# A change to a kernel

A Trainium2 kernel in raw Bass. Each change is traced through the code before it is run; then its result is given, and at the end why.

## The inputs

From the reference program:

~~~python
kernel_name = 'mk_decoder_postln_d1_seqx_r4_5dc5e0'
~~~

The reference program's inputs, by name, type and shape:

~~~text
x: float32 [4, 512, 256]
ctx_512: float32 [4, 512, 128]
L0_attn_emb_weight: float32 [32, 16]
L0_attn_qkv_w: float32 [3072, 256]
L0_attn_o_w: float32 [256, 1024]
L0_xattn_Wk: float32 [256, 256]
L0_xattn_bk: float32 [256]
L0_xattn_Wq: float32 [256, 256]
L0_xattn_bq: float32 [256]
L0_xattn_Wv: float32 [256, 256]
L0_xattn_bv: float32 [256]
L0_xattn_Wck: float32 [128, 256]
L0_xattn_bck: float32 [256]
L0_xattn_Wcq: float32 [256, 256]
L0_xattn_bcq: float32 [256]
L0_xattn_Wcv: float32 [128, 256]
L0_xattn_bcv: float32 [256]
L0_xattn_Wp: float32 [256, 256]
L0_xattn_bp: float32 [256]
L0_ffn_W1: float32 [256, 64]
L0_ffn_b1: float32 [64]
L0_ffn_W2: float32 [64, 8]
L0_ffn_b2: float32 [8]
L0_ffn_Wa: float32 [8, 256, 1024]
L0_ffn_Wb: float32 [8, 1024, 256]
~~~

## The kernel

This version passes the check below. Parts that the changes do not touch are left out, as marked.

~~~python
from contextlib import ExitStack
import numpy as np
import concourse.bass as bass
from concourse import mybir
from concourse.alu_op_type import AluOpType as ALU
ACT = mybir.ActivationFunctionType
AX = mybir.AxisListType
F32, F16, I32 = mybir.dt.float32, mybir.dt.float16, mybir.dt.int32
P = 128
B, S, C, CC = 4, 512, 256, 128
NT = S // P
KC = C // P
H1, D1 = 16, 64
PAIRS = H1 // 2
H2, D2 = 16, 16
G2 = 4
GROUPS = H2 // G2
CG = G2 * D2
BUCKETS, MAX_DIST = 32, 128
BAND = 2 * S - P
LINE = 2 * S
# ... lines 22 to 28 left out
WS = 16.0
QS = WS * WS
MAXROW = 256.0
MASK = 2.0 ** 15
SC1 = D1 ** -0.5
SC2 = D2 ** -0.5
DMA = 16
def semaphores(nc, ctx, phase, names):
    return {n: ctx.enter_context(nc.semaphore(f"{phase}_{n}")) for n in names.split()}
class Transposed:
    def __init__(self, nc, ctx, name, banks, x_acc, ident, halves):
        self.sm = semaphores(nc, ctx, name, "pe hi out")
# ... lines 41 to 43 left out
    def tensor(self, pe, ready, first=0, end=B):
        for n, (b, k) in list(enumerate(self.steps))[first * KC:end * KC]:
            if k == 0:
                ready(pe, b)
            bank = self.banks[n % len(self.banks)]
            if n >= len(self.banks):
                pe.wait_ge(self.sm["out"], n + 1 - len(self.banks))
            for t in range(NT):
                o = (b * NT + t) * C + k * P
                mm = pe.transpose(bank[:, t * P:(t + 1) * P], self.x_acc[:, o:o + P], self.ident[:, :])
            mm.then_inc(self.sm["pe"], 1)
    def scalar(self, act, first=0, end=B):
        for n, (b, k) in list(enumerate(self.steps))[first * KC:end * KC]:
            act.wait_ge(self.sm["pe"], n + 1)
            act.activation(self.hi[:, k, b * S:(b + 1) * S], self.banks[n % len(self.banks)][:, :], ACT.Copy
                           ).then_inc(self.sm["hi"], 1)
    def vector(self, dve, first=0, end=B):
        for n, (b, k) in list(enumerate(self.steps))[first * KC:end * KC]:
            bank, xs = self.banks[n % len(self.banks)], slice(b * S, (b + 1) * S)
            dve.wait_ge(self.sm["hi"], n + 1)
            dve.tensor_tensor(self.lo[:, k, xs], bank[:, :], self.hi[:, k, xs], ALU.subtract).then_inc(self.sm["out"], 1)
# ... lines 65 to 68 left out
        self.sm = semaphores(nc, ctx, name, "stats aggr var root inv shift even odd")
# ... lines 70 to 74 left out
        sm, own = self.sm, range(b * NT, (b + 1) * NT)
# ... lines 76 to 88 left out
        sm, own = self.sm, slice(b * NT, (b + 1) * NT)
# ... lines 90 to 111 left out
class Second:
    def __init__(self, nc, ctx, x_acc):
        self.norm = LayerNorm(nc, ctx, "n1", x_acc)
        self.tri_q, self.identm, self.ident16, self.cx, self.held = (
            ctx.enter_context(nc.sbuf_tensor(f"a2_{n}", shape, F16))
# ... lines 117 to 119 left out
        self.whi, self.wlo = (self.held[:, SPARE + i * W2:SPARE + (i + 1) * W2] for i in range(2))
        self.sm = semaphores(nc, ctx, "a2", "pe_self act_self dve_self pe_cross act_cross dve_cross st_self st_cross moved")
        self.wost = ctx.enter_context(nc.sbuf_tensor("a2_wost", [P, PAIRS, C], F32))
# ... lines 123 to 126 left out
        self.braw, self.bias = (ctx.enter_context(nc.sbuf_tensor(f"a2_{n}", [P, 2 * GROUPS], F32)) for n in ("braw", "bias"))
# ... lines 128 to 130 left out
        mm = pe.matmul(out, w, x, start=first and i == 0, stop=last and i == len(steps) - 1)
# ... lines 132 to 161 left out
def attention_1(nc, io, x_acc, xhi, xlo, ident, second, lines32, lines16, far_lines, halves2):
    with ExitStack() as ctx:
        def sb(n, shape, dt=F32):
            return ctx.enter_context(nc.sbuf_tensor(f"a1_{n}", shape, dt))
        def bank(n):
            return ctx.enter_context(nc.psum_tensor(f"a1_{n}", [P, 512], F32))
        sm = semaphores(nc, ctx, "a1", "x0 x1 x2 x3 w0 w1 w2 w3 near0 near1 "
# ... lines 169 to 175 stand in the diff
        natk = second.natk
        wohi, wolo, wost = sb("wohi", [P, PAIRS, C], F16), sb("wolo", [P, PAIRS, C], F16), second.wost
        ones = sb("ones", [P, 1], F16)
        carrier = sb("carrier", [1, 4])
        near = sb("near", [P, H1, REACH])
        rtile = sb("rtile", [P, 3, 2, BAND], F16)
        nat = [sb(f"nat{p}", [P, 4, S], F16) for p in range(2)]
        q1 = [sb(f"q1{c}", [P, 2, S], F16) for c in range(3)]
        k1 = [sb(f"k1{c}", [P, 2, S], F16) for c in range(3)]
        q2 = [sb(f"q2{c}", [ROWS1, 2, S], F16) for c in range(3)]
        k2 = [sb(f"k2{c}", [ROWS1, 2, S], F16) for c in range(3)]
        v = [sb(f"v{c}", [P, NT, P]) for c in range(3)]
        junk = [sb(f"junk{p}", [P, S], F16) for p in range(2)]
        mx = [sb(f"mx{p}", [P, NT, 2], F16) for p in range(2)]
        pt = sb("pt", [P, RING, S])
        ps = [sb(f"ps{h}", [P, S]) for h in range(2)]
        psh = [sb(f"psh{h}", [P, 2, S], F16) for h in range(2)]
        r = [sb(f"r{p}", [P, 2, NT]) for p in range(2)]
        a16 = [sb(f"a16{p}", [P, 2, S], F16) for p in range(2)]
        part = [sb(f"part{i}", [P, C]) for i in range(4)]
# ... lines 196 to 202 stand in the diff
        flat = pt[:, :, :].rearrange("p a s -> p (a s)")
        CUTS, CUT = 8, 2 * W_UNIT
        w_cuts = [(n % KC, slice(n // KC * CUT, (n // KC + 1) * CUT)) for n in range(CUTS)]
        wst = [flat[:, n * CUT:(n + 1) * CUT] for n in range(CUTS)]
        turned = Transposed(nc, ctx, "t1", bank_e, x_acc, ident, (xhi, xlo))
        norm = second.norm
        W2_CUTS = [slice(i * (W2 // 2), (i + 1) * (W2 // 2)) for i in range(2)]
        w2_raw = wost[:, :, :].rearrange("p a c -> p (a c)")[:, 0:W2 // 2]
        craw = wost[:, :, :].rearrange("p a (t c) -> p (a t) c", c=CC)
        bank_br = [*bank_m, bank_a]
        UNITS = PAIRS * B
        SLOTS = UNITS + 4
        LAST = UNITS - 2
        MOVES = 13
        TURN2, CONTEXT2, SELF2, QUERIES2, KEYS2 = (0, 1), 2, 3, 4, 5
        def out_banks(u, qb):
# ... lines 219 to 224 stand in the diff
        def sync(sp):
            def load_toeplitz(u):
                if u >= 3:
                    sp.wait_ge(sm["dve_b"], 8 * (u - 3) + 8)
                sp.dma_start(rtile[:, u % 3, :, :], bass.AP(lines16.tensor, 2 * (u % PAIRS) * LINE, [[1, P], [LINE, 2], [1, BAND]])
                             ).then_inc(sm[f"rt{u % 3}"], DMA)
            def load_near(pair):
                h = slice(2 * pair, 2 * pair + 2)
                sp.dma_start(near[:, h, :], bass.AP(lines32.tensor, 2 * pair * S + NEAR_AT, [[1, P], [S, 2], [1, REACH]])
# ... lines 234 to 237 left out
            def load_w(n):
                k, cut = w_cuts[n]
                sp.dma_start(wst[n], io["qkv_wT"][k * P:(k + 1) * P, cut]).then_inc(sm[f"w{n // KC}"], DMA)
            def store_first(sp):
                sp.wait_ge(second.sm["dve_self"], 1)
                store_self(sp, second, halves2, 0)
                sp.wait_ge(second.sm["dve_cross"], 1)
# ... lines 245 to 273 stand in the diff
                pair, c, n = u % PAIRS, u % 3, nat[u % 2]
                if u >= 3:
                    sp.wait_ge(sm["pe_s"], 8 * (u - 3) + 8)
                sp.dma_start(q2[c][D1 + 2:ROWS1, :, :], bass.AP(far_lines.tensor, 2 * pair * S, [[H1 * S, 2 * NT], [S, 2], [1, S]])
# ... lines 278 to 290 left out
                if u == 0:
                    sp.dma_start(wost[:, :, :], io["o_wT"].rearrange("(h p) c -> p h c", p=P)).then_inc(sm["wo"], DMA)
                if u + 1 < UNITS:
                    load_toeplitz(u + 1)
                if u + 1 < PAIRS:
                    load_near(u + 1)
# ... lines 297 to 303 stand in the diff
                    sp.dma_start(w2_raw, io["w2"][:, W2_CUTS[1]]).then_inc(sm["w2_in"], DMA)
                if u == 12:
                    sp.wait_ge(sm["w2_lo"], 2)
                    sp.dma_start(craw, io["ctx"].rearrange("b (t p) c -> p (b t) c", p=P)).then_inc(sm["ld_ctx"], DMA)
            store_first(sp)
# ... lines 309 to 327 stand in the diff
                        pe.wait_ge(sm["act_rows"], 2 * u - 2)
                    turned.done(pe, u // PAIRS + 1)
                else:
                    pe.wait_ge(sm["dve_a"], 2 * u + 1)
                o, xs = u % PAIRS * W_UNIT + i * P, slice(u // PAIRS * S, (u // PAIRS + 1) * S)
                steps = [(w, x, k) for k in range(KC) for w, x in ((whi, xhi), (wlo, xhi), (whi, xlo))]
                for n, (w, x, k) in enumerate(steps):
# ... lines 335 to 346 left out
            def maximum(u, qb):
                n = nat[u % 2]
                if qb == 0:
                    pe.wait_ge(sm["act_a"], 2 * u + 2)
                    if u == 0:
                        pe.wait_ge(sm["st_ev"], 11)
# ... lines 353 to 357 left out
            def rows(u):
# ... lines 359 to 362 left out
                if u == 0:
                    pe.wait_ge(sm["ld_id16"], DMA)
# ... lines 365 to 367 left out
            def score(u, j):
# ... lines 369 to 378 left out
                pe.matmul(bank_s[h][:, :], k2[c][:, h, ks], q2[c][:, h, ::-1], start=False, stop=True).then_inc(sm["pe_s"], 1)
# ... lines 380 to 389 left out
            def sums(u):
                if u < UNITS - 1:
                    pe.wait_ge(sm["pool_lo"], 2 * u + 2)
                else:
                    pe.wait_ge(sm["dve_lo"], 2)
# ... lines 395 to 405 left out
                mm.then_inc(sm["pe_sum"], 1)
            def project_out(u, qb):
                n = 4 * u + qb
# ... lines 409 to 415 stand in the diff
                elif n > 4 * LAST + 1:
                    pe.wait_ge(sm["dve_e1"], n - 1 - 4 * LAST)
                elif n > 0:
# ... lines 419 to 421 left out
                for n, (i, w) in enumerate(((0, wohi), (0, wolo), (1, wohi))):
                    for h in range(2):
                        hd = slice(h * D1, (h + 1) * D1)
                        mm = pe.matmul(out_banks(u, qb)[h][:, 0:C], a16[u % 2][hd, i, tok], w[hd, u % PAIRS, :], start=n == 0,
# ... lines 426 to 428 left out
            def bridge(e):
                to = bank_br[e % 3]
# ... lines 431 to 434 left out
                else:
                    pe.wait_ge(sm["dve_br"], e - 2)
# ... lines 437 to 441 left out
                elif e == CONTEXT2:
                    pe.wait_ge(sm["ld_ctx"], DMA)
# ... lines 444 to 448 left out
                else:
                    pe.wait_ge(sm["dve_br"], TURN2[1] + 1)
                    at = [QK_AT + c * GROUPS * P if e == SELF2 else CQ_AT + c * C for c in range(KC)]
                    mm = product(pe, to[:, :], [(second.whi[:, o:o + P], second.wlo[:, o:o + P], xhi[:, c, 0:S], xlo[:, c, 0:S])
                                                for c, o in enumerate(at)])
                mm.then_inc(sm["pe_br"], 1)
            for t in range(SLOTS):
                for i in range(NT):
# ... lines 457 to 459 left out
                    if t < UNITS:
                        if i == 1:
                            proj_qk(t, 0)
                        if i == 2:
# ... lines 464 to 471 stand in the diff
                        rows(t - 2)
                    if i == 0 and 0 <= t - 4 < UNITS:
# ... lines 474 to 479 left out
                    if 0 <= u < UNITS:
                        pv(u, (i + 2) % 4)
# ... lines 482 to 488 stand in the diff
                act.activation(whi[:, k, cut], wst[n], ACT.Copy, scale=WS).then_inc(sm["wsa"], 1)
            def split_wo():
                act.wait_ge(sm["wo"], DMA)
                act.activation(wohi[:, :, :], wost[:, :, :], ACT.Copy, scale=WS).then_inc(sm["woa"], 1)
            def split_w2(n):
                act.wait_ge(sm["w2_in"], DMA * (n + 1))
                act.activation(second.whi[:, W2_CUTS[n]], w2_raw, ACT.Copy, scale=WS).then_inc(sm["w2_hi"], 1)
            def bridge(e):
                frm = bank_br[e % 3][:, :]
                act.wait_ge(sm["pe_br"], e + 1)
                if e in TURN2:
                    act.activation(xhi[:, e - TURN2[0], 0:S], frm, ACT.Copy).then_inc(sm["act_br"], 1)
                elif e == CONTEXT2:
                    act.activation(second.chi[:, 0:S], frm, ACT.Copy).then_inc(sm["act_br"], 1)
                else:
# ... lines 504 to 518 stand in the diff
                    act.wait_ge(sm["pe_b"], 8 * u - 8)
                    act.wait_ge(moved[(u - 2) % 3], MOVES * DMA * ((u - 2) // 3 + 1))
                act.activation(nat[u % 2][:, 2 * i, :], bank_a[:, :], ACT.Copy).then_inc(sm["act_a"], 1)
            def store_v(u):
# ... lines 523 to 525 left out
                act.activation(v[u % 3][:, :, :].rearrange("p a b -> p (a b)"), bank_a[:, :], ACT.Copy).then_inc(sm["act_v"], 1)
            def rows(u):
# ... lines 528 to 530 left out
                for h in range(2):
                    act.activation(q2[u % 3][D1:D1 + 2, h, :], bank_a[0:2, :], ACT.Copy
                                   ).then_inc(sm["act_rows"], 1)
            def exponential(u, j):
                n = 8 * u + j
                if n >= RING:
                    w, jw = divmod(n - RING, 8)
# ... lines 538 to 544 stand in the diff
                act.wait_ge(sm["pool_p"], 6 * u + 5 + h)
                if u > 0:
                    act.wait_ge(sm["pe_sum"], u)
                act.activation(psh[h][:, 0, :], ps[h][:, :], ACT.Copy).then_inc(sm["act_ps"], 1)
            def high_o(u):
# ... lines 550 to 553 left out
                act.activation(a16[u % 2][:, 0, :], bank_o[:, :], ACT.Copy, scale=1 / WS).then_inc(sm["act_o"], 1)
            def weigh(u, qb):
# ... lines 556 to 560 left out
                act.activation(part[n % 4][:, :], bank_e[1][:, 0:C], ACT.Identity, scale=r[u % 2][:, 1, qb:qb + 1]
                               ).then_inc(sm["act_x"], 1)
            for t in range(SLOTS):
                for i in range(NT):
# ... lines 565 to 568 left out
                        exponential(u, (i + 3) % 4 * 2)
                    if t < UNITS:
                        if i > 0 and i < 3:
# ... lines 572 to 585 stand in the diff
                    if 0 <= u < UNITS:
# ... lines 587 to 592 stand in the diff
                        split_w2(t // 10)
                    if (t, i) == (34, 0):
                        norm.root(act, 0)
                    if (t, i) == (34, 1):
                        norm.odd(act, 0)
# ... lines 598 to 612 stand in the diff
                                         ).then_inc(sm["w2_lo"], 1)
            def bridge(e):
                frm = bank_br[e % 3][:, :]
                dve.wait_ge(sm["act_br"], e + 1)
                if e in TURN2:
                    k = e - TURN2[0]
                    dve.tensor_tensor(xlo[:, k, 0:S], frm, xhi[:, k, 0:S], ALU.subtract).then_inc(sm["dve_br"], 1)
                elif e == CONTEXT2:
                    dve.tensor_tensor(second.clo[:, 0:S], frm, second.chi[:, 0:S], ALU.subtract).then_inc(sm["dve_br"], 1)
                else:
                    to, o = {SELF2: (second.nat, 0), QUERIES2: (second.natc, GROUPS), KEYS2: (natk, GROUPS + GROUPS // 2)}[e]
                    dve.scalar_tensor_tensor(to[:, 1, :], frm, second.bias[:, o:o + 1], to[:, 0, :], ALU.add, ALU.subtract
                                             ).then_inc(second.sm["dve_self" if e == SELF2 else "dve_cross"], 1)
# ... lines 626 to 637 stand in the diff
                dve.tensor_tensor(n[:, 2 * i + 1, :], bank_a[:, :], n[:, 2 * i, :], ALU.subtract).then_inc(sm["dve_a"], 1)
            def maximum(u, qb):
                if qb == 0 and u > 1:
# ... lines 641 to 649 left out
            def add_bias(u, j):
# ... lines 651 to 655 left out
                dve.tensor_tensor(bank_s[h][:, first:end], bank_s[h][:, first:end],
                                  near[:, u % PAIRS * 2 + h, at:at + end - first], ALU.add).then_inc(sm["dve_s"], 1)
# ... lines 658 to 666 left out
            def add_out(u, qb):
# ... lines 668 to 671 left out
                if u > LAST:
                    dve.wait_ge(sm["dve_e1"], 4 * (u - 1 - LAST) + qb + 1)
                o = (u // PAIRS * NT + qb) * C
                dve.scalar_tensor_tensor(x_acc[:, o:o + C], out_banks(u, qb)[0][:, 0:C], r[u % 2][:, 0, qb:qb + 1], x_acc[:, o:o + C],
                                         ALU.mult, ALU.add).then_inc(sm["dve_x"], 1)
                if u >= LAST:
                    dve.wait_ge(sm["pe_e1"], 4 * u + qb + 1)
                    dve.wait_ge(sm["dve_x"], 4 * u + qb + 1)
                    dve.scalar_tensor_tensor(x_acc[:, o:o + C], out_banks(u, qb)[1][:, 0:C], r[u % 2][:, 1, qb:qb + 1], x_acc[:, o:o + C],
                                             ALU.mult, ALU.add).then_inc(sm["dve_e1"], 1)
            for t in range(SLOTS):
                for i in range(NT):
                    u = t - 2 if i > 0 else t - 3
                    if i == 2 and 0 <= t - 3 < UNITS:
                        low_o(t - 3)
                    if 0 <= u < UNITS:
# ... lines 688 to 701 stand in the diff
                        invert(t - 4)
                    if 0 <= t - 1 < UNITS:
                        maximum(t - 1, i)
# ... lines 705 to 708 left out
                    if t == 11 and i == 1:
                        dve.wait_ge(sm["cst2"], 3 * DMA)
                        dve.tensor_scalar(second.bias[:, :], second.braw[:, :], WS, None, ALU.mult).then_inc(sm["bias"], 1)
# ... lines 712 to 721 left out
        def gpsimd(pool):
            pool.memset(ones[:, :], WS).then_inc(sm["ones"], 1)
# ... lines 724 to 733 left out
            def low_sum(u, h):
                pool.wait_ge(sm["act_ps"], 2 * u + h + 1)
                pool.tensor_tensor(psh[h][:, 1, :], ps[h][:, :], psh[h][:, 0, :], ALU.subtract).then_inc(sm["pool_lo"], 1)
            def add_out(u, qb):
                n = 4 * u + qb
                pool.wait_ge(sm["act_x"], n + 1)
# ... lines 740 to 745 stand in the diff
                    if 0 <= u < LAST:
                        add_out(u, (i + 3) % 4)
                    if i == 3 and 0 <= t - 2 < UNITS:
# ... lines 749 to 760 left out
def attention_2_and_experts(nc, io, x_acc, xhi, xlo, ident, second, halves2, out):
    with ExitStack() as ctx:
        def sb(n, shape, dt=F32):
            return ctx.enter_context(nc.sbuf_tensor(f"a2_{n}", shape, dt))
        def bank(n):
            return ctx.enter_context(nc.psum_tensor(f"a2_{n}", [P, 512], F32))
        def halves(buffer, first, shape):
            return buffer.bitcast(F16)[:, first:first + shape]
        sm = semaphores(nc, ctx, "a2", "pe_f act_f dve_f row pe_b dve_b dve_n pe_rows act_rows pe_s act_s pool_sel pe_o act_o pe_t dve_r "
                                       "dve_y pool_y ld_out vb cst fixed cleared added")
        sm.update(second.sm)
        ps = semaphores(nc, ctx, "post", "pe_y act_y pe_w dve_w stats aggr var root inv scaled pe_x act_x total dve_lo")
# ... lines 773 to 776 left out
        whi, wlo, chi, clo, bias = second.whi, second.wlo, second.chi, second.clo, second.bias
# ... lines 778 to 796 left out
        bank_m, bank_s = ([bank(f"{n}{i}") for i in range(3)] for n in "ms")
        bank_a, bank_o = bank("a"), bank("o")
# ... lines 799 to 816 left out
        HALF = KC * FF
# ... lines 818 to 846 left out
        CUTS = 4
        CUT = 2 * HALF // CUTS
# ... lines 849 to 885 left out
        before = dict(zip(uses[1:], uses))
# ... lines 887 to 892 left out
        def sync(sp):
# ... lines 894 to 929 left out
            for u in range(UNITS_E):
# ... lines 931 to 935 left out
                if u >= 2:
                    sp.wait_ge(ex["lo"], CUTS * (u - 1))
# ... lines 938 to 948 left out
        def tensor(pe):
            def make(n):
                b, part = fill(n)
                to = bank_s[n % 3]
# ... lines 953 to 1099 left out
            def upward(u, f):
                c3, b = u % TOPK, u // TOPK
                if f == 0:
                    pe.wait_ge(ex["lo"], CUTS * u + CUTS // 2)
                    if u % TOPK == 0:
                        pe.wait_ge(ps["dve_lo"], KC * (b + 1))
# ... lines 1106 to 1117 left out
            def downward(u, t, part):
                c3, tok = u % TOPK, slice(t * P, (t + 1) * P)
                if t == 0 and part == 0:
                    pe.wait_ge(ex["lo"], CUTS * u + CUTS)
# ... lines 1122 to 1178 left out
            for slot in SLOTS:
                for n in range(ROUNDS):
# ... lines 1181 to 1197 left out
                    if (slot, n) == (4, 4):
                        pe.wait_ge(ps["dve_lo"], KC * LAST - 1)
                        turn_x(LAST, 0, bank_a)
                    if (slot, n) == (4, 5):
                        pe.wait_ge(ps["dve_lo"], KC * LAST)
                        turn_x(LAST, 1, bank_o)
                    if (slot, n) == (4, 8):
                        pe.wait_ge(ps["dve_lo"], KC * B)
# ... lines 1206 to 1213 left out
        def scalar(act):
# ... lines 1215 to 1217 left out
            def make(n):
                b, part = fill(n)
                frm, xs = bank_s[n % 3], slice(b * S, (b + 1) * S)
# ... lines 1221 to 1223 left out
                elif part < 3:
                    act.activation(xhi[:, part - 1, xs], frm[:, :], ACT.Copy).then_inc(sm["act_f"], 1)
# ... lines 1226 to 1235 left out
            def high_cross(u):
# ... lines 1237 to 1240 left out
                act.activation(natc[:, 0, :], bank_a[:, :], ACT.Identity, bias=bias[:, o:o + 1]).then_inc(sm["act_cross"], 1)
            def rows(u):
# ... lines 1243 to 1245 left out
                act.activation(hr[:, :], bank_a[0:2 * G2, :], ACT.Copy).then_inc(sm["act_rows"], 1)
# ... lines 1247 to 1254 left out
            def out_of_bank(u, x):
# ... lines 1256 to 1258 left out
                act.activation(osb[x][:, :], bank_o[:, :], ACT.Copy).then_inc(sm["act_o"], 1)
            def turned_y(b, c, frm):
# ... lines 1261 to 1267 left out
                act.activation(yts[b][:, c, :], frm[:, :], ACT.Identity, bias=vb[:, c:c + 1]).then_inc(ps["act_y"], 1)
            def root_y(b, count=1):
                own_t = slice(b * NT, (b + count) * NT)
                act.wait_ge(ps["var"], b + count)
                act.activation(pr3[:, 1, own_t], pr3[:, 0, own_t], ACT.Sqrt, scale=0.25).then_inc(ps["root"], count)
            def turned_x(b, c, frm):
                act.wait_ge(ps["pe_x"], KC * b + c + 1)
                act.activation(xhi[:, c, b * S:(b + 1) * S], frm[:, :], ACT.Copy, scale=0.5).then_inc(ps["act_x"], 1)
            def route(r, part, frm):
# ... lines 1277 to 1281 left out
                elif part == 1:
# ... lines 1283 to 1285 left out
                    act.activation(ht[0:RH, 0:n], frm[0:RH, 16:16 + n], ACT.Tanh, bias=b1[:, :]).then_inc(rt["act"], 1)
                else:
                    act.wait_ge(rt["v"], STEPS * r + 2)
                    act.activation(p[0:n, :], frm[0:n, 32:32 + E], ACT.Exp, bias=top[0:n, 1:2]).then_inc(rt["act"], 1)
            def split(u, c):
# ... lines 1291 to 1301 left out
                act.activation(ewhi[c3][:, part], raw[i][:, part], ACT.Copy, scale=WS).then_inc(ex["hi"], 1)
            def gelu(u, f):
# ... lines 1304 to 1308 left out
                act.activation(h[f % 4], up[f % 4][:, :], ACT.Gelu_apprx_tanh, scale=1 / WS).then_inc(ex["act_h"], 1)
            def high(u, f):
                act.wait_ge(ex["act_h"], FT * u + f + 1)
                act.activation(hh[u % 2][:, f, :], h[f % 4], ACT.Copy).then_inc(ex["hh"], 1)
# ... lines 1313 to 1383 left out
        def vector(dve):
            dve.memset(bank_o[:, :], 0.0).then_inc(sm["cleared"], 1)
            dve.memset(ht[RH:RH + 1, :], 1.0).then_inc(rt["one"], 1)
            def make(n):
                b, part = fill(n)
                frm, xs = bank_s[n % 3], slice(b * S, (b + 1) * S)
                if part < 3:
                    hi, lo = (chi[:, xs], clo[:, xs]) if part == 0 else (xhi[:, part - 1, xs], xlo[:, part - 1, xs])
                    dve.wait_ge(sm["act_f"], n + 1)
                    dve.tensor_tensor(lo, frm[:, :], hi, ALU.subtract).then_inc(sm["dve_f"], 1)
            def low_self(u):
                dve.wait_ge(sm["act_self"], u)
                dve.scalar_tensor_tensor(nat[:, 1, :], bank_a[:, :], bias[:, u % GROUPS:u % GROUPS + 1], nat[:, 0, :],
                                         ALU.add, ALU.subtract).then_inc(sm["dve_self"], 1)
            def low_cross(u):
                dve.wait_ge(sm["act_cross"], u - 1)
                o = cross_bias(u)
                dve.scalar_tensor_tensor(natc[:, 1, :], bank_a[:, :], bias[:, o:o + 1], natc[:, 0, :],
                                         ALU.add, ALU.subtract).then_inc(sm["dve_cross"], 1)
            def maximum(u, i):
# ... lines 1404 to 1407 left out
                for h in range(2):
                    j, to = 32 * u + 2 * i + h, h * G2 + pair * 2 + x
# ... lines 1410 to 1412 left out
            def negative(u):
# ... lines 1414 to 1416 left out
                dve.tensor_scalar(mx16[:, :, :], mx[u % 2][:, :, :], -1 / MAXROW, None, ALU.mult).then_inc(sm["dve_n"], 1)
            def weigh(u, x):
# ... lines 1419 to 1424 left out
                dve.tensor_tensor(ys[x][:, :, :], back[:, :, 0:D2], r[x][:, :].unsqueeze(2).to_broadcast([P, NT * G2, D2]),
                                  ALU.mult).then_inc(sm["dve_y"], 1)
            def add_y(b, i, frm):
# ... lines 1428 to 1430 left out
                dve.tensor_tensor(x_acc[:, o:o + 2 * C], frm[:, :], x_acc[:, o:o + 2 * C], ALU.add).then_inc(ps["dve_w"], 1)
# ... lines 1432 to 1450 left out
            def low_x(b, c, frm):
                xs = slice(b * S, (b + 1) * S)
                dve.wait_ge(ps["act_x"], KC * b + c + 1)
                dve.tensor_reduce(totals[:, c, b:b + 1], frm[:, :], AX.X, ALU.add).then_inc(ps["total"], 1)
                dve.scalar_tensor_tensor(xlo[:, c, xs], frm[:, :], 0.5, xhi[:, c, xs], ALU.mult, ALU.subtract
                                         ).then_inc(ps["dve_lo"], 1)
# ... lines 1457 to 1495 left out
            def split_first(c):
# ... lines 1497 to 1502 left out
                dve.tensor_scalar(ewhi[0][:, part], raw[0][:, part], WS, None, ALU.mult).then_inc(ex["first"], 1)
# ... lines 1504 to 1506 left out
            def split(u, c):
                c3, part = u % TOPK, slice(c * CUT, (c + 1) * CUT)
                dve.wait_ge(ex["hi"], CUTS * (u - 1) + c + 1)
                dve.scalar_tensor_tensor(ewlo[c3][:, part], raw[u % 2][:, part], WS, ewhi[c3][:, part], ALU.mult, ALU.subtract
                                         ).then_inc(ex["lo"], 1)
            def low(u, f):
                dve.wait_ge(ex["hh"], FT * u + f + 1)
                dve.tensor_tensor(hl[u % 2][:, f, :], h[f % 4], hh[u % 2][:, f, :], ALU.subtract).then_inc(ex["hl"], 1)
# ... lines 1515 to 1668 left out
def decoder_layer(nc, io, out):
    nc.disable_value_cache = True
    lines32 = nc.dram_tensor("lines32", (H1, S), F32, kind="Internal").ap()
    lines16 = nc.dram_tensor("lines16", (H1, LINE), F16, kind="Internal").ap()
    far_lines = nc.dram_tensor("far_lines", (NT, 2, H1, S), F16, kind="Internal").ap()
    halves2 = nc.dram_tensor("halves2", (B * GROUPS, 2, P, 2 * S), F16, kind="Internal").ap()
    with ExitStack() as ctx:
        x_acc = ctx.enter_context(nc.sbuf_tensor("x_acc", [P, B * NT * C], F32))
        ident = ctx.enter_context(nc.sbuf_tensor("ident", [P, P], F32))
        with ExitStack() as halves:
            xhi = halves.enter_context(nc.sbuf_tensor("xhi", [P, KC, B * S], F16))
            xlo = halves.enter_context(nc.sbuf_tensor("xlo", [P, KC, B * S], F16))
            second = Second(nc, halves, x_acc)
            attention_1(nc, io, x_acc, xhi, xlo, ident, second, lines32, lines16, far_lines, halves2)
            attention_2_and_experts(nc, io, x_acc, xhi, xlo, ident, second, halves2, out)
def bucket_lines():
    offset = np.arange(LINE) - (S - 1)
    half, exact = BUCKETS // 2, BUCKETS // 4
    far = np.abs(offset)
    coeff = (half - exact) / np.log(MAX_DIST / exact)
# ... lines 1689 to 1695 stand in the diff
    blocks = []
    for kb in range(NT):
        first, last = kb * P - (FAR1 - 1), kb * P + P - 1 + FAR1 - 1
        blocks.append(np.where(q < first, hot[:, LINE - 2:LINE - 1], np.where(q > last, hot[:, 0:1], 0)))
    return np.concatenate([rev, hot[:, S // 2:S // 2 + S]] + blocks, 1)
def layouts(inp):
    f = np.float32
    g = {k: np.asarray(v) for k, v in inp.items()}
    io = {"x": g["x"], "ctx": g["ctx_512"], "emb": g["L0_attn_emb_weight"],
          "qkv_wT": g["L0_attn_qkv_w"].reshape(3, PAIRS, P, C).transpose(3, 1, 0, 2).reshape(C, -1), "o_wT": g["L0_attn_o_w"].T}
# ... lines 1706 to 1709 left out
    for kb in range(NT):
# ... lines 1711 to 1729 left out
        io[n] = np.concatenate([m.reshape(2, P // 2, P).transpose(1, 0, 2)] * 2)
# ... lines 1731 to 1746 left out
    io = {k: nc.dram_tensor(f"in_{k}", a.shape, mybir.dt.from_np(a.dtype), kind="ExternalInput").ap()
          for k, a in arrays.items()}
# ... lines 1749 to 1752 left out
~~~

## The check

Each version is built for the chip and then run in the instruction-level simulator with its race detector on. The run must end, and the outputs must be finite and agree with the reference within bounds. A version can fail by a data race, a semaphore race, a deadlock, NaN or inf, wrong values, a read of memory that it has not written, or a refusal by the build. The simulator fills memory that was never written with NaN and refuses most reads of bytes that still belong to an earlier tile.

## Change 1, to the kernel above

~~~diff
--- before.py
+++ after.py
@@ -169,7 +169,7 @@
                                        "rt0 rt1 rt2 ld_id ld_bias st_pe st_ev st_r st_l st_f wo cst wsa wsb woa wob ones "
                                        "pe_a act_a act_v dve_a moved0 moved1 moved2 pe_b dve_b pe_rows act_rows pe_s dve_s act_s pool_p act_ps "
                                        "pool_lo pe_sum dve_r pe_o act_o dve_o pe_e0 pe_e1 dve_x act_x pool_x "
-                                       "cst2 w2_in w2_hi w2_lo ld_ctx bias pe_br act_br dve_br dve_e1 dve_lo ld_id16")
+                                       "emb ld_emb wsp cst2 w2_in w2_hi w2_lo ld_ctx bias pe_br act_br dve_br dve_e1 dve_lo ld_id16")
         moved = [sm[f"moved{c}"] for c in range(3)]
         W_UNIT, RING = 3 * P, 12
         whi, wlo = sb("whi", [P, KC, PAIRS * W_UNIT], F16), second.early.rearrange("p (k w) -> p k w", k=KC)
@@ -196,7 +196,12 @@
         bank_a, bank_o = bank("a"), bank("o")
         bank_s, bank_m, bank_e = ([bank(f"{n}{i}") for i in range(2)] for n in "sme")
         scratch = near[:, :, :].rearrange("p h c -> p (h c)")
-        emb, hot = scratch[0:BUCKETS, 0:H1], scratch[0:BUCKETS, H1:H1 + 7 * S]
+        emb, rest = scratch[0:BUCKETS, 0:H1], scratch[0:BUCKETS, H1:2 * H1]
+        emb16 = scratch[0:BUCKETS, 2 * H1:4 * H1].bitcast(F16).rearrange("p (n h) -> p n h", h=H1)
+        hot = scratch[0:BUCKETS, 4 * H1:4 * H1 + 7 * S // 2].bitcast(F16)
+        bank_l = [*bank_s, *bank_m, *bank_s, bank_m[0]]
+        LINE_PARTS = [(0,), (0,), (0, 1, 2)] + NT * [(0, 1)]
+        OWN_CUTS = 2
         line_r = psh[0][0:H1, :, :].rearrange("p a s -> p (a s)")
         line_near = ps[0][0:H1, :]
         far_st = wost[:, :, :].rearrange("p a c -> p (a c)").bitcast(F16)[0:H1, :].rearrange("p (k i s) -> p k i s", k=NT, i=2)
@@ -219,6 +224,8 @@
             return bank_s if u >= LAST and qb % 2 == 1 else bank_e
         def bridge_at(t, i):
             return {(34, 3): (*TURN2, CONTEXT2), (35, 0): (SELF2,), (35, 1): (QUERIES2,), (35, 2): (KEYS2,)}.get((t, i), ())
+        def turned_at(t, i):
+            return {(0, 3): 1, (2, 0): 2, (3, 0): 3}.get((t, i))
         def near_columns(kb):
             first = S - 1 - (kb * P + P - 1 + FAR1 - 1)
             return max(first, 0), min(first + REACH, S), max(-first, 0)
@@ -245,29 +252,32 @@
                 store_cross(sp, second, halves2, 0, second.natc)
                 sp.wait_ge(second.sm["dve_cross"], 2)
                 store_cross(sp, second, halves2, 1, second.natk)
+            sp.dma_start(emb, io["emb"]).then_inc(sm["ld_emb"], DMA)
+            sp.dma_start(hot, io["buckets"]).then_inc(sm["ld_bias"], DMA)
             sp.dma_start(ident[:, :], io["ident"]).then_inc(sm["ld_id"], DMA)
             load_x(0)
             load_w(0)
             load_w(1)
-            sp.dma_start(emb, io["emb"]).then_inc(sm["ld_bias"], DMA)
-            sp.dma_start(hot, io["buckets"]).then_inc(sm["ld_bias"], DMA)
             for c in range(3):
                 sp.dma_start(k2[c][D1:ROWS1, :, :], io["select1"]).then_inc(sm["cst"], DMA)
             sp.dma_start(second.ident16[:, :], io["ident16"]).then_inc(sm["ld_id16"], DMA)
+            sp.wait_ge(sm["st_ev"], 2)
+            sp.dma_start(lines16, line_r).then_inc(sm["st_r"], DMA)
+            load_w(2)
+            sp.wait_ge(sm["st_ev"], 3)
+            sp.dma_start(lines32, line_near).then_inc(sm["st_l"], DMA)
+            load_w(3)
+            sp.wait_ge(sm["st_r"], DMA)
+            load_toeplitz(0)
             for b in range(1, B):
                 load_x(b)
-                load_w(2 * b)
-                load_w(2 * b + 1)
-            sp.wait_ge(sm["st_ev"], 2)
-            sp.dma_start(lines16, line_r).then_inc(sm["st_r"], DMA)
-            sp.wait_ge(sm["st_ev"], 3)
-            sp.dma_start(lines32, line_near).then_inc(sm["st_l"], DMA)
+                if b > 1:
+                    load_w(2 * b)
+                    load_w(2 * b + 1)
             sp.wait_ge(sm["st_ev"], 11)
             sp.dma_start(far_lines.rearrange("k i h s -> h k i s"), far_st).then_inc(sm["st_f"], DMA)
             sp.wait_ge(sm["st_pe"], 7)
-            sp.wait_ge(sm["st_r"], DMA)
             sp.wait_ge(sm["st_l"], DMA)
-            load_toeplitz(0)
             load_near(0)
             sp.wait_ge(sm["st_f"], DMA)
             for u in range(UNITS):
@@ -297,7 +307,7 @@
                 if u == 4:
                     for dst, name in ((second.tri_q[:, :, :], "tri_q"), (second.identm[:, :, :], "identm"), (second.braw[:, :], "b2")):
                         sp.dma_start(dst, io[name]).then_inc(sm["cst2"], DMA)
-                    sp.wait_ge(sm["wob"], 1)
+                    sp.wait_ge(sm["wob"], 2)
                     sp.dma_start(w2_raw, io["w2"][:, W2_CUTS[0]]).then_inc(sm["w2_in"], DMA)
                 if u == 8:
                     sp.wait_ge(sm["w2_lo"], 1)
@@ -309,19 +319,28 @@
         def x_ready(engine, b):
             engine.wait_ge(sm[f"x{b}"], DMA)
         def tensor(pe):
+            def line(i):
+                pe.wait_ge(sm["emb"], 1 if i < 2 else 4)
+                if i == 0:
+                    pe.wait_ge(sm["ld_bias"], DMA)
+                if i > 3:
+                    pe.wait_ge(sm["st_ev"], i - 3)
+                for n in LINE_PARTS[i]:
+                    mm = pe.matmul(bank_l[i][0:H1, :], emb16[:, n, :], hot[:, i * S:(i + 1) * S], start=n == 0,
+                                   stop=n == LINE_PARTS[i][-1])
+                mm.then_inc(sm["st_pe"], 1)
+            line(0)
+            line(1)
             pe.wait_ge(sm["ld_id"], DMA)
             turned.tensor(pe, x_ready, 0, 1)
-            pe.wait_ge(sm["ld_bias"], 2 * DMA)
-            for i, to in enumerate((*bank_s, bank_a, *bank_m, *bank_s)):
-                if i > 4:
-                    pe.wait_ge(sm["st_ev"], i - 4)
-                pe.matmul(to[0:H1, :], emb, hot[:, i * S:(i + 1) * S], start=True, stop=True).then_inc(sm["st_pe"], 1)
+            line(2)
             turned.done(pe, 1)
             def proj_qk(u, i):
                 if i == 0:
-                    pe.wait_ge(sm["wsb"], min(2 * (u % PAIRS // 2) + 2 if u < PAIRS else CUTS, CUTS))
-                    if u == 0:
-                        pe.wait_ge(sm["st_ev"], 3)
+                    if u < OWN_CUTS:
+                        pe.wait_ge(sm["wsb"], OWN_CUTS)
+                    elif u < PAIRS:
+                        pe.wait_ge(sm["wsp"], 2 * (u // 2 * KC))
                     if u == 1:
                         pe.wait_ge(sm["act_v"], 1)
                     if u > 1:
@@ -409,7 +428,7 @@
                 if qb == 0:
                     pe.wait_ge(sm["dve_o"], u + 1)
                     if u == 0:
-                        pe.wait_ge(sm["wob"], 1)
+                        pe.wait_ge(sm["wob"], 2)
                     pe.wait_ge(sm["dve_r"], u + 1)
                 if n == 4 * LAST + 1:
                     pe.wait_ge(sm["act_s"], 8 * UNITS)
@@ -464,8 +483,13 @@
                             proj_qk(t, 1)
                         if i == 3:
                             proj_v(t)
-                    if t < B - 1 and i == 0:
-                        turned.tensor(pe, x_ready, t + 1, t + 2)
+                    if t == 0 and i > 0:
+                        line(i + 2)
+                    if (t, i) == (0, 3):
+                        line(6)
+                    b = turned_at(t, i)
+                    if b is not None:
+                        turned.tensor(pe, x_ready, b, b + 1)
                     if 0 <= u < UNITS:
                         score(u, (i + 3) % 4 * 2 + 1)
                     if i == 0 and 0 <= t - 2 < UNITS:
@@ -482,7 +506,6 @@
                     for e in bridge_at(t, i):
                         bridge(e)
         def scalar(act):
-            turned.scalar(act, 0, 1)
             def split_w(n):
                 k, cut = w_cuts[n]
                 act.wait_ge(sm[f"w{n // KC}"], KC * DMA)
@@ -504,15 +527,24 @@
                     act.wait_ge(sm["pe_a"], 3 * UNITS)
                     to, o = {SELF2: (second.nat, 0), QUERIES2: (second.natc, GROUPS), KEYS2: (natk, GROUPS + GROUPS // 2)}[e]
                     act.activation(to[:, 0, :], frm, ACT.Identity, bias=second.bias[:, o:o + 1]).then_inc(sm["act_br"], 1)
+            def line(i):
+                act.wait_ge(sm["st_pe"], i + 1)
+                to = (line_r[:, 0:S], line_r[:, S:], line_near)[i]
+                act.activation(to, bank_l[i][0:H1, :], ACT.Copy).then_inc(sm["st_ev"], 1)
+            def far_line(kb):
+                act.wait_ge(sm["st_pe"], kb + 4)
+                act.wait_ge(sm["st_ev"], 2 * kb + 3)
+                act.activation(far_st[:, kb, 0, :], bank_l[3 + kb][0:H1, :], ACT.Copy).then_inc(sm["st_ev"], 1)
+            act.wait_ge(sm["ld_emb"], DMA)
+            act.activation(emb16[:, 0, :], emb, ACT.Copy, scale=QS / SC1).then_inc(sm["emb"], 1)
+            act.wait_ge(sm["emb"], 2)
+            act.activation(emb16[:, 1, :], rest, ACT.Copy).then_inc(sm["emb"], 1)
+            line(0)
+            line(1)
+            turned.scalar(act, 0, 1)
+            line(2)
             split_w(0)
             split_w(1)
-            for i, (to, frm) in enumerate(((line_r[:, 0:S], bank_s[0]), (line_r[:, S:], bank_s[1]), (line_near, bank_a))):
-                act.wait_ge(sm["st_pe"], i + 1)
-                act.activation(to, frm[0:H1, :], ACT.Copy).then_inc(sm["st_ev"], 1)
-            for kb in range(NT):
-                act.wait_ge(sm["st_pe"], kb + 4)
-                act.activation(far_st[:, kb, 0, :], (*bank_m, *bank_s)[kb][0:H1, :], ACT.Copy).then_inc(sm["st_ev"], 1)
-                act.wait_ge(sm["st_ev"], 2 * kb + 5)
             def evacuate(u, i):
                 act.wait_ge(sm["pe_a"], 3 * u + 1 + i)
                 if i == 0 and u > 1:
@@ -538,7 +570,10 @@
                     act.wait_ge(sm["pe_o"], 4 * w + jw // 2 + 1)
                     act.wait_ge(sm["pool_p"], 6 * w + 2 * (max(jw // 2, 1) - 1) + jw % 2 + 1)
                 else:
-                    act.wait_ge(sm["wsb"], (n * S + S - 1) // CUT + 1)
+                    cuts = (n * S + S - 1) // CUT + 1
+                    act.wait_ge(sm["wsb"], min(cuts, OWN_CUTS))
+                    if cuts > OWN_CUTS:
+                        act.wait_ge(sm["wsp"], 2 * (cuts - OWN_CUTS))
                 act.wait_ge(sm["dve_s"], n + 1)
                 act.activation(pt[:, n % RING, ::-1], bank_s[j % 2][:, :], ACT.Exp, scale=SC1 / QS).then_inc(sm["act_s"], 1)
             def high_sum(u, h):
@@ -572,14 +607,16 @@
                             evacuate(t, i - 1)
                         if i == 3:
                             store_v(t)
-                    if t < B - 1:
-                        if i == 0:
-                            turned.scalar(act, t + 1, t + 2)
-                        if i == 1:
-                            split_w(2 * t + 2)
-                            split_w(2 * t + 3)
-                    if t == 2 and i == 2:
-                        split_wo()
+                    if t == 0 and i > 0:
+                        far_line(i - 1)
+                    if (t, i) == (0, 3):
+                        far_line(3)
+                    b = turned_at(t, i)
+                    if b is not None:
+                        turned.scalar(act, b, b + 1)
+                    if (t, i) in ((0, 3), (1, 1), (1, 2)):
+                        split_w(2 * (t + i) - (2 if t > 0 else 4))
+                        split_w(2 * (t + i) - (1 if t > 0 else 3))
                     if i == 2 and 0 <= t - 3 < UNITS:
                         high_sum(t - 3, 0)
                         high_sum(t - 3, 1)
@@ -587,6 +624,8 @@
                         exponential(u, (i + 3) % 4 * 2 + 1)
                     if i == 0 and 0 <= t - 2 < UNITS:
                         rows(t - 2)
+                    if (t, i) == (2, 0):
+                        split_wo()
                     if 0 <= t - 4 < LAST:
                         weigh(t - 4, i)
                     if t in (6, 10) and i == 1:
@@ -598,15 +637,10 @@
                     for e in bridge_at(t, i):
                         bridge(e)
         def vector(dve):
-            turned.vector(dve, 0, 1)
             def split_w(n):
                 k, cut = w_cuts[n]
                 dve.wait_ge(sm["wsa"], n + 1)
                 dve.scalar_tensor_tensor(wlo[:, k, cut], wst[n], WS, whi[:, k, cut], ALU.mult, ALU.subtract).then_inc(sm["wsb"], 1)
-            def split_wo():
-                dve.wait_ge(sm["woa"], 1)
-                dve.scalar_tensor_tensor(wolo[:, :, :], wost[:, :, :], WS, wohi[:, :, :], ALU.mult, ALU.subtract
-                                         ).then_inc(sm["wob"], 1)
             def split_w2(n):
                 dve.wait_ge(sm["w2_hi"], n + 1)
                 dve.scalar_tensor_tensor(second.wlo[:, W2_CUTS[n]], w2_raw, WS, second.whi[:, W2_CUTS[n]], ALU.mult, ALU.subtract
@@ -626,12 +660,17 @@
             def low_sum(h):
                 dve.wait_ge(sm["act_ps"], 2 * UNITS - 1 + h)
                 dve.tensor_tensor(psh[h][:, 1, :], ps[h][:, :], psh[h][:, 0, :], ALU.subtract).then_inc(sm["dve_lo"], 1)
+            def far_line(kb):
+                dve.wait_ge(sm["st_ev"], 2 * kb + 4)
+                dve.tensor_tensor(far_st[:, kb, 1, :], bank_l[3 + kb][0:H1, :], far_st[:, kb, 0, :], ALU.subtract
+                                  ).then_inc(sm["st_ev"], 1)
+            dve.wait_ge(sm["emb"], 1)
+            dve.scalar_tensor_tensor(rest, emb, QS / SC1, emb16[:, 0, :], ALU.mult, ALU.subtract).then_inc(sm["emb"], 1)
+            dve.wait_ge(sm["emb"], 3)
+            dve.tensor_tensor(emb16[:, 2, :], rest, emb16[:, 1, :], ALU.subtract).then_inc(sm["emb"], 1)
+            turned.vector(dve, 0, 1)
             split_w(0)
             split_w(1)
-            for kb in range(NT):
-                dve.wait_ge(sm["st_ev"], 2 * kb + 4)
-                dve.tensor_tensor(far_st[:, kb, 1, :], (*bank_m, *bank_s)[kb][0:H1, :], far_st[:, kb, 0, :], ALU.subtract
-                                  ).then_inc(sm["st_ev"], 1)
             def low(u, i):
                 n = nat[u % 2]
                 dve.wait_ge(sm["act_a"], 2 * u + 1 + i)
@@ -688,14 +727,13 @@
                         add_bias(u, (i + 3) % 4 * 2)
                     if t < UNITS and 0 < i < 3:
                         low(t, i - 1)
-                    if t < B - 1:
-                        if i == 0:
-                            turned.vector(dve, t + 1, t + 2)
-                        if i == 1:
-                            split_w(2 * t + 2)
-                            split_w(2 * t + 3)
-                    if t == 2 and i == 2:
-                        split_wo()
+                    if t == 0 and i > 0:
+                        far_line(i - 1)
+                    if (t, i) == (0, 3):
+                        far_line(3)
+                    b = turned_at(t, i)
+                    if b is not None:
+                        turned.vector(dve, b, b + 1)
                     if 0 <= u < UNITS:
                         add_bias(u, (i + 3) % 4 * 2 + 1)
                     if i == 0 and 0 <= t - 4 < UNITS:
@@ -740,6 +778,21 @@
                 pool.wait_ge(sm["dve_x"], n + 1)
                 o = (u // PAIRS * NT + qb) * C
                 pool.tensor_tensor(x_acc[:, o:o + C], x_acc[:, o:o + C], part[n % 4][:, :], ALU.add).then_inc(sm["pool_x"], 1)
+            def split_w(n):
+                k, cut = w_cuts[n]
+                m = 2 * (n - OWN_CUTS)
+                pool.wait_ge(sm["wsa"], n + 1)
+                pool.tensor_scalar(wst[n], wst[n], WS, None, ALU.mult).then_inc(sm["wsp"], 1)
+                pool.wait_ge(sm["wsp"], m + 1)
+                pool.tensor_tensor(wlo[:, k, cut], wst[n], whi[:, k, cut], ALU.subtract).then_inc(sm["wsp"], 1)
+            def split_wo():
+                pool.wait_ge(sm["woa"], 1)
+                pool.tensor_scalar(wost[:, :, :], wost[:, :, :], WS, None, ALU.mult).then_inc(sm["wob"], 1)
+                pool.wait_ge(sm["wob"], 1)
+                pool.tensor_tensor(wolo[:, :, :], wost[:, :, :], wohi[:, :, :], ALU.subtract).then_inc(sm["wob"], 1)
+            for n in range(OWN_CUTS, CUTS):
+                split_w(n)
+            split_wo()
             for t in range(SLOTS + 1):
                 for i in range(NT):
                     u = t - 4 if i > 0 else t - 5
@@ -1689,7 +1742,7 @@
     distant = exact + (np.log(np.maximum(far, 1).astype(np.float32) / np.float32(exact)) * np.float32(coeff)).astype(np.int32)
     bucket = np.where(offset > 0, half, 0) + np.where(far < exact, far, np.minimum(distant, half - 1))
     assert all(len(set(bucket[(offset * sign >= FAR1) & (far < S)])) == 1 for sign in (-1, 1))
-    hot = (bucket[None, :] == np.arange(BUCKETS)[:, None]).astype(np.float32) * np.float32(QS / SC1)
+    hot = (bucket[None, :] == np.arange(BUCKETS)[:, None]).astype(np.float16)
     rev = np.zeros_like(hot)
     rev[:, :LINE - 1] = hot[:, :LINE - 1][:, ::-1]
     q = np.arange(S)
~~~

### Trace

1. The diff in order.
   - Semaphores `emb`, `ld_emb`, `wsp` are added.
   - `emb`, `rest`, `emb16` and fp16 `hot` are cut from `near`. `bank_l` is s0, s1, m0, m1, s0, s1, m0, with `LINE_PARTS` and `OWN_CUTS = 2`.
   - `turned_at` moves transposes 1, 2, 3 to (0,3), (2,0), (3,0).
   - The sync queue reorders loads; `wob` is awaited at 2.
   - PE gets `line(i)`, and `proj_qk` waits on `wsb` or `wsp`.
   - ACT gets `line`, `far_line`, the emb splits and a new `split_w` schedule; `exponential` waits on `wsp`, and `split_wo` moves to (2,0).
   - DVE loses `split_wo` and cuts 2 to 7, and gets `far_line` and the emb remainders.
   - Pool gets `split_w(n)` for n = 2..7 and `split_wo`.
   - The host makes `hot` fp16 without the scale.

2. The new scratch: `emb` takes columns 0..15, `rest` 16..31, `emb16` 32..63 (32 fp32 columns give 64 fp16, so four parts of 16, three used). `hot` starts at 64 with 1792 fp32 columns, or 3584 fp16 = 7 * 512. It ends at 1856, below the old end of 3600. No two pieces overlap, and every `line` matmul operand is now fp16 on both sides.

3. Does the `emb` chain order its writers? ACT waits `ld_emb` 16, writes part 0, count 1. DVE waits 1, writes `rest`, count 2. ACT waits 2, writes part 1, count 3. DVE waits 3, writes part 2, count 4. PE uses part 0 at count 1 and the others only at 4. Each increment is alone in its interval, so this closes.

4. `bank_l` reuse: i=4 takes s0 after `st_ev` 1, i=5 takes s1 after 2, i=6 takes m0 after 3. m1 at i=3 is free. `st_ev` becomes 1, 2, 3 from `line`. Then for kb=0 ACT waits 3 and makes 4, DVE waits 4 and makes 5; for kb=3 ACT waits 9 and makes 10, DVE makes 11. `maximum(0, 0)` on PE waits `st_ev` 11 before bank_m is reused. Bank a no longer carries a line, which explains the removed wait of 3 in `proj_qk`.

5. Can the sync queue block? It waits `st_ev` 2 and 3, both from ACT before slot 0, then `st_r`. `load_x(1)` and the loads of cuts 4 to 7 are issued before the wait for 11, so `turned` at (0,3) gets x1. `load_w(2)` and `load_w(3)` are also out before then. No cycle appears.

6. Transposes in `bank_e`: the last, b=3, is at (3,0). On DVE `low_o(0)` is at (3,2), later, and PE's `project_out(0, 0)` waits `dve_o` 1. The omitted lines of `Transposed` are not needed for that.

7. The ACT cut schedule is run by hand: `if (t, i) in ((0, 3), (1, 1), (1, 2))` with `split_w(2 * (t + i) - (2 if t > 0 else 4))` and `split_w(2 * (t + i) - (1 if t > 0 else 3))`.
   - (0,3): 6 - 4 = 2 and 6 - 3 = 3.
   - (1,1): 4 - 2 = 2 and 4 - 1 = 3.
   - (1,2): 6 - 2 = 4 and 6 - 1 = 5.

   With 0 and 1 beforehand, ACT splits 0, 1, 2, 3, 2, 3, 4, 5. Cuts 2 and 3 come twice; cuts 6 and 7 never.

8. Is the second pass over cut 2 harmless? ACT's `split_w` waits only `act.wait_ge(sm[f"w{n // KC}"], KC * DMA)`, which is `w1` at 32 and long met, then reads `wst[2]` and rewrites `whi` for cut 2. Pool's `split_w(2)` waits `wsa` 3, given by the first pass, then runs `pool.tensor_scalar(wst[n], wst[n], WS, ...)` in place and `pool.tensor_tensor(wlo..., wst[n], whi[...])`.
   The in-place write of `wst[2]` and ACT's second read of it need an order. ACT's first `wsp` wait is in `exponential`, and only where `cuts > OWN_CUTS`. `exponential` runs for u = 0 from t = 2, after (1,1). Between (0,3) and (1,1) ACT waits on PE's `pe_a`; PE for u = 0 and 1 waits `wsb` 2, not `wsp`. Pool's only increments by then are `ones` and `wsp` as far as printed. Nothing orders the pair.
   The Trainium skill's overview says that the engines run in parallel and synchronise only through semaphores. The same holds between ACT's second write of `whi` cut 2 and Pool's read of it.

9. Do the counts cover the later cuts? The repeated passes lift `wsa` to 5 and 6. Pool's `split_w(4)` waits `wsa` 5, met by the repeat of cut 2, and reads `whi` of cut 4, which ACT writes only at (1,2). That is another unordered pair, and possibly a read of unwritten `whi`. The total of 8 also satisfies `split_w(7)`, so nothing hangs. `whi` of cuts 6 and 7 has no writer; PE reads it at u = 6 and 7, unwritten. If the in-place scaling won, `whi` of cut 2 would also come out 16 times too large.

10. The remaining places. `exponential` writes `pt` over cut storage after `wsp` 2*(cuts-2), matching Pool's two increments per cut, for the cuts as counted. `split_wo` on Pool makes `wob` 1 and 2, and both PE and sync wait 2. Pool touches SBUF only in its new instructions, so the bar on PSUM operands is met.

11. Weighing: the first fault met is the repeated ACT pass over cuts 2 and 3 at (1,1), unordered with Pool's in-place scaling on every schedule. The missing cuts 6 and 7 would give a read of unwritten `whi` only later, at u = 6. The early Pool read of cut 4 follows the repeated pass, since the repeat's own increment releases it. The forecast is a data race on `wst[2]` or `whi` of cut 2, with a read of unwritten `whi` behind it as the next possibility.

Verdict before the run: it fails with a data race (chance of passing: 2 in 100).

### Result

The version failed with a data race.

~~~text
RaceCondition: Single-core race (core 0)
READ(a1_pt) without proper synchronization with prior op WRITE(a1_pt) which is Pool instruction #7, but this READ is only synchronized with Pool instructions through #4.
Prior Instruction I-10144 :  PL TensorScalarPtr wait:S[a1_wsa]>=3 out=[dt.float32@a1_pt_set+1536:[[6144, 128], [1, 768]]] in=[dt.float32@a1_pt_set+1536:[[6144, 128], [1, 768]], 16] op0=AluOpType.mult reverse0=False op1=AluOpType.bypass reverse1=False apply_transpose=False is_tensor_scalar_addr=False is_scalar_tensor_tensor=False is_tensor_tensor_scan=False negate_second_output=False  update:S[a1_wsp]++1
Current Instruction I-5661 : ACT Activation wait:S[a1_w1]>=32 out=[dt.float16@a1_whi_set+768:[[6144, 128], [1, 768]]] in=[dt.float32@a1_pt_set+1536:[[6144, 128], [1, 768]], 0, 16, 0] func=ActivationFunctionType.Copy  update:S[a1_wsa]++1
~~~

## Trying a fix

Steps 7 and 8 found this: the ACT read waiting `w1` 32 is the repeated pass over cut 2, racing Pool's in-place `tensor_scalar` released by `wsa` 3. Both new ACT index expressions must yield 4, 5 at (1,1) and 6, 7 at (1,2); added waits would leave cuts 6 and 7 unwritten.

~~~diff
--- before.py
+++ after.py
@@ -616,6 +616,6 @@
                         turned.scalar(act, b, b + 1)
                     if (t, i) in ((0, 3), (1, 1), (1, 2)):
-                        split_w(2 * (t + i) - (2 if t > 0 else 4))
-                        split_w(2 * (t + i) - (1 if t > 0 else 3))
+                        split_w(2 * (t + i) - (0 if t > 0 else 4))
+                        split_w(2 * (t + i) + (1 if t > 0 else -3))
                     if i == 2 and 0 <= t - 3 < UNITS:
                         high_sum(t - 3, 0)
~~~

ACT now splits 0 to 7 once each, so `wsa` n + 1 means that cut n is read and its `whi` written before Pool scales it. Pool's twelve `wsp` increments then match the waits in `proj_qk` and `exponential`. Cuts 4 to 7 are loaded before the `st_ev` 11 wait, so no cycle shows. A hidden race in the moved transposes or in `split_wo`, behind left-out lines, remains the main risk, and a modest one. Chance of passing: 88 in 100.

The patched version passed the check.

By the arithmetic, the two index expressions now give 2 and 3 at (0,3), 4 and 5 at (1,1), and 6 and 7 at (1,2), and the run shows no race left in the simulator; the patched version was not run on a chip. The patch cures the fault. It adds no wait and keeps the three slots and Pool's share of the change. The printed code shows no other place to mend.

## Why change 1 failed

The rule: where a counting semaphore releases an in-place write of a source, every read on another engine that needs the old values must be ordered before that write, by the increments that the release counts or by another wait. It comes from the code and the message.

Before the change, ACT split cuts `2 * t + 2` and `2 * t + 3` once each for t = 0 to 2. DVE's `split_w` only read `wst[n]`, so nothing scaled the source in place.

A chip would compute wrong values too: after the Pool scaling, the repeated pass would make `whi` of cut 2 sixteen times too large, and `whi` of cuts 6 and 7 has no writer on any schedule (not run).

The trace in hindsight. Steps 7 and 8 decided it and hold, and the message names their pair on `wst[2]`. Step 9's further faults recount correctly: the repeat of cut 2 lifts `wsa` to 5 and releases Pool's `split_w(4)` before ACT's split of cut 4 at (1,2), and cuts 6 and 7 have no ACT split. The patched version has neither, since each cut is split once and in order. The failing run stopped at the race, so the unwritten read that step 9 expects was not seen. Step 11 is wrong that the missing cuts 6 and 7 would give a read of unwritten `whi` only at u = 6: Pool's `split_w(6)` waits `wsa` 7, which ACT's split of cut 4 at (1,2) gives, and it would already read the unwritten `whi`. The pass of the patched version settles, for the simulator, the doubts of steps 3 to 6. Steps 6 and 8 rested partly on lines left out.

To carry over. When converted pieces are moved to new slots by an index formula, list the index at every slot and check that each piece occurs exactly once and in order, especially where a counting semaphore releases an in-place write of the source on another engine.
